# A change to a kernel

A Trainium2 kernel in raw Bass. Each change is traced through the code before it is run; then its result is given, and at the end why.

## The inputs

From the reference program:

~~~python
kernel_name = 'mk_gnn_preln_d1_gnn_r64_586c95'
~~~

The reference program's inputs, by name, type and shape:

~~~text
x: float32 [100000, 160]
src: int32 [25000]
dst: int32 [25000]
edge_attr_3: float32 [25000, 3]
edge_attr_64: float32 [25000, 64]
L0_gnn_W_skip0: float32 [64, 96]
L0_gnn_W_skip1: float32 [32, 32]
L0_gnn_W_nl0: float32 [64, 64]
L0_gnn_W_nl1: float32 [32, 32]
L0_gnn_W_fc1: float32 [64, 64]
L0_gnn_W_fc2: float32 [64, 224]
L0_gnn_W_out_s: float32 [96, 96]
L0_gnn_W_out_v: float32 [128, 32]
~~~

## The kernel

This version passes the check below. Parts that the changes do not touch are left out, as marked.

~~~python
from contextlib import ExitStack
import concourse.bass as bass
from concourse import mybir
ALU = mybir.AluOpType
ACT = mybir.ActivationFunctionType
F32 = mybir.dt.float32
F16 = mybir.dt.float16
BF16 = mybir.dt.bfloat16
I32 = mybir.dt.int32
AX_X = mybir.AxisListType.X
P = 128
EPS = 1e-5
def gnn_layer(nc, x, src, dst, edge_vec, edge_feat_t, w_skip0, w_skip1, w_nl0, w_nl1,
              w_fc1, w_fc2, w_out_s, w_out_v, out):
    N, F = x.shape
    S = w_skip0.shape[0]
    V = w_skip1.shape[0]
    SG = w_skip0.shape[1]
    W = w_fc2.shape[1]
    Z = SG + 3 * V
    assert (S, V, F, SG, W) == (64, 32, 160, 96, 224)
    ET, NT = src.shape
    GE = 4
    NG = NT // GE
    EF = w_fc1.shape[0]
    assert NT % GE == 0
    G = 8
    MN = P * G
    NM = -(-N // MN)
    LAST_P = (N - (NM - 1) * MN) // G
    assert N % G == 0
    BPM = G // 2
    NB = NM * BPM
    CAP = P // 2
    BR, BLOCK, BATCH = 20, 10, 5
# ... lines 36 to 38 left out
    LOCAL, NODE = Z, Z + 1
    TU = SG + 6 * V
    TS = 256
    messages = nc.dram_tensor("messages", (1 + ET * NT, MW), F32).ap()
    with ExitStack() as ctx:
        def sb(name, shape, dt=F32):
            return ctx.enter_context(nc.sbuf_tensor(name, shape, dt))
        def sem(name):
            return ctx.enter_context(nc.semaphore(name))
# ... lines 48 to 56 left out
        neg_half = sb("neg_half", [P, G])
# ... lines 58 to 90 left out
        wsk_a = sb("wsk_a", [P, SG + 2 * V])
        wsk_z = sb("wsk_z", [P, 4 * V])
        wnl_a = sb("wnl_a", [P, S + 2 * V])
# ... lines 94 to 96 left out
        wo_s = sb("wo_s", [S + V, SG])
        wo_v = sb("wo_v", [P, 2 * V])
        wo_u = sb("wo_u", [P, 2 * V])
# ... lines 100 to 102 left out
        both = sb("both", [ET, 2, BATCH])
# ... lines 104 to 109 left out
        msg = sb("msg", [ET, 2, GE, Z + V])
# ... lines 111 to 113 left out
        U, XU = 4, 8
        LV = 16
        SEED = 1597463007.0
        xb = sb("xb", [P, XU, G, F])
        n_stat = sb("n_stat", [P, 2, U * G, 6])
        n_sum = sb("n_sum", [P, 2, 5, U * G])
        n_seed = sb("n_seed", [P, 2, U * G], I32)
        n_step = sb("n_step", [P, 2, 2, U * G])
        n_rstd = sb("n_rstd", [P, 2, U * G])
        n_bias = sb("n_bias", [P, 2, U * G])
        nn = sb("nn", [P, 2, 2, F, 4])
        with ExitStack() as msg_ctx:
# ... lines 126 to 128 left out
            xg = sb_msg("xg", [P, D, GE, F])
# ... lines 130 to 134 left out
            hn = sb_msg("hn", [ET, 2, F, GE])
# ... lines 136 to 141 left out
            w4xv = sb_msg("w4xv", [ET, GE, 3, V])
            cr_a = sb_msg("cr_a", [ET, GE, 3, V])
            cr_b = sb_msg("cr_b", [ET, GE, 3, V])
            tpt = sb_msg("tpt", [P, 2, 3 * ET])
        RC = 10
        NC = NT // RC
        CREDIT = 2 * RC
        again = sb("again", [ET, 2, RC, MW])
        rel = sb("rel", [ET, 2, RC])
        macro_base = sb("macro_base", [ET, 1])
        iota_key = sb("iota_key", [ET, MN])
        key_hot = sb("key_hot", [ET, 2, MN])
        slot_m = sb("slot_m", [P, U, BPM], I32)
# ... lines 155 to 161 stand in the diff
        s_w = sem("s_w")
        s_clr = sem("s_clr")
        s_const = sem("s_const")
        s_gp_steps = sem("s_gp_steps")
        s_dve_steps = sem("s_dve_steps")
        s_tab = sem("s_tab")
        s_sqrt = sem("s_sqrt")
        s_wready = sem("s_wready")
        s_row0 = sem("s_row0")
        s_held = sem("s_held")
        b_hot = sem("b_hot")
        b_pre = sem("b_pre")
        b_rank = sem("b_rank")
# ... lines 175 to 208 left out
        e_w4xv = sem("e_w4xv")
        e_gp = sem("e_gp")
        e_tp = sem("e_tp")
        e_tt = sem("e_tt")
        e_ttsb = sem("e_ttsb")
        e_m = sem("e_m")
        e_msb = sem("e_msb")
        e_st = [sem("e_st0"), sem("e_st1")]
        class Nodes:
            def __init__(self, name):
                self.x = [sem(f"{name}_x{u}") for u in range(XU)]
                self.idx = sem(f"{name}_idx")
                self.g = [sem(f"{name}_g{u}") for u in range(U)]
# ... lines 222 to 232 stand in the diff
        FIRST, SECOND, OPEN, ROUNDS = "first", "second", "open", "rounds"
        main = Nodes("n")
        redo = Nodes("r")
        r_iota = sem("r_iota")
        r_key = sem("r_key")
        r_m = [sem("r_m0"), sem("r_m1")]
        r_rel = sem("r_rel")
        r_base = sem("r_base")
        r_used = sem("r_used")
        weight_loads = [(wfc2[0:EF, :], w_fc2), (wfc2[EF:2 * EF, :], w_fc2)]
        for j in range(2):
            part = slice(EF * j, EF * j + EF)
            weight_loads.append((wfc1[part, part], w_fc1))
        weight_loads += [(wo_s[:, :], w_out_s), (wo_u[S:2 * S, V:2 * V], w_out_v[0:S, :]),
                         (wo_u[0:2 * V, 0:V], w_out_v[S:S + 2 * V, :]),
                         (wsk_a[0:S, 0:SG], w_skip0), (wnl_a[0:S, 0:S], w_nl0)]
        for j in range(2):
            weight_loads.append((wo_v[2 * V * j:2 * V * j + 2 * V, V * j:V * j + V], w_out_v[S:S + 2 * V, :]))
            rows = slice(S + V * j, S + V * j + V)
            weight_loads += [(wsk_a[rows, SG + V * j:SG + V * j + V], w_skip1),
                             (wnl_a[rows, S + V * j:S + V * j + V], w_nl1)]
        for j in range(4):
            cols = slice(V * j, V * j + V)
            weight_loads += [(wsk_z[j:P:4, cols], w_skip1), (wnl_z[j:P:4, cols], w_nl1)]
        def wait(eng, s, value):
            if not (isinstance(value, int) and value <= 0):
                eng.wait_ge(s, value)
        def earlier(q, b, depth, per):
            return q // depth * per if isinstance(q, int) else (q - b) * (per // depth)
# ... lines 262 to 286 left out
        def macros(eng, body):
            full = (NM - 4 - XU) // XU
            for i in range(XU):
                body(i, i % XU)
            with eng.Fori(0, full) as r:
                for u in range(XU):
                    body(XU * r + (XU + u), u)
            for i in range(XU + XU * full, NM):
                body(i, i % XU)
        def macro_exists(i):
            return not isinstance(i, int) or 0 <= i < NM
        with ExitStack() as psum_ctx:
# ... lines 299 to 306 left out
            p_x = bank[2][0:ET, :].rearrange("p (t c) -> p t c", c=TS)[:, :, 0:F]
            p_m = bank[3][0:ET, 0:2 * (V + Z)].rearrange("p (t c) -> p t c", c=V + Z)
# ... lines 309 to 312 left out
            f_x = bank[3][0:ET, :].rearrange("p (t c) -> p t c", c=TS)[:, :, 0:F]
            q_t = [bank[h][:, 0:5 * P] for h in range(2)]
            q_z = [bank[2 + h][:, :].rearrange("p (t c) -> p t c", c=TS) for h in range(2)]
            block = psum_ctx.enter_context(nc.Block())
            @block.sync
            def _(sp):
# ... lines 319 to 330 left out
                def load_f(q, c):
                    wait(sp, e_h1, q - 1)
# ... lines 333 to 339 left out
                def nodes(n, every, parts=(FIRST, SECOND, OPEN, ROUNDS)):
                    def load_x(i, u):
                        rows = x[bass.ds(i * MN, MN), :].rearrange("(p g) f -> p g f", g=G)
                        sp.dma_start(xb[:, u, :, :], rows).then_inc(n.x[u], 16)
                    def load_last(u):
                        rows = x[(NM - 1) * MN:N, :].rearrange("(p g) f -> p g f", g=G)
                        sp.dma_start(xb[0:LAST_P, u, :, :], rows).then_inc(n.x[u], 16)
                    def store_o(i, u):
                        sp.wait_ge(n.res, i + 1)
                        if isinstance(i, int) and i == NM - 1:
                            rows = out[(NM - 1) * MN:N, :].rearrange("(p g) f -> p g f", g=G)
                            sp.dma_start(rows, ob[0:LAST_P, u % U, :, :]).then_inc(n.st[u % U], 16)
                        else:
                            rows = out[bass.ds(i * MN, MN), :].rearrange("(p g) f -> p g f", g=G)
                            sp.dma_start(rows, ob[:, u % U, :, :]).then_inc(n.st[u % U], 16)
                    if OPEN in parts:
                        for i in range(XU):
# ... lines 357 to 359 left out
                    def round_n(i, u):
                        if macro_exists(i - 1):
                            store_o(i - 1, (u + 7) % XU)
                        if isinstance(i, int) and i + 7 == NM - 1:
                            load_last((u + 7) % XU)
                        elif macro_exists(i + 7) and macro_exists(i - 1):
                            load_x(i + 7, (u + 7) % XU)
                        if every:
# ... lines 368 to 374 left out
                    store_o(NM - 1, (NM - 1) % XU)
                    for u in range(U):
                        sp.wait_ge(n.st[u], 16 * len(range(u, NM, U)))
# ... lines 378 to 384 left out
            def _(pool):
# ... lines 386 to 400 left out
                def gathers(q, b, tiles=range(GE)):
                    wait(pool, e_norm, q - D + 1)
# ... lines 403 to 413 left out
                def tile_b(t, k, q):
                    if k % BATCH == BATCH - 1:
# ... lines 416 to 419 left out
                        wait(pool, b_slot, (BR - BR // BATCH) * (q - 1) + k - k // BATCH)
# ... lines 421 to 423 left out
                        pool.tensor_tensor(evens[:, b, :], both[:, b, :], rounder[:], ALU.add).then_inc(b_split, 1)
                        pool.wait_ge(b_share, 2 * n + 1)
                        pool.tensor_tensor(share[:, b, :], share[:, b, :], first_slot[:, tiles], ALU.add).then_inc(b_share, 1)
# ... lines 427 to 432 left out
                        pool.tensor_tensor(slot[:, first:k + 1], evens[:, b, :], share[:, b, :], ALU.add).then_inc(b_dec, 1)
                        r = k % BLOCK
                        wait(pool, b_tab, t - BLOCK + 1)
# ... lines 436 to 447 left out
                def round_e(q, b):
# ... lines 449 to 452 left out
                    if within(q - 1):
# ... lines 454 to 456 left out
                        wait(pool, e_tp, p)
                        pool.tensor_tensor(cr_a[:, :, 0:2, :], w4xv[:, :, 1:3, :],
                                           h[:, :, 2:4].unsqueeze(3).to_broadcast((ET, GE, 2, V)), ALU.mult)
                        pool.tensor_tensor(cr_a[:, :, 2, :], w4xv[:, :, 0, :],
                                           h[:, :, 1:2].to_broadcast((ET, GE, V)), ALU.mult).then_inc(e_gp, 1)
                def nodes(n, every):
                    def fetch(i, u):
                        m = u % U
                        wait(pool, n.z, 2 * (i - U) + 2)
# ... lines 466 to 471 left out
                    if not every:
                        fetch(0, 0)
                        fetch(1, 1)
                    def round_n(i, u):
                        if macro_exists(i + 2) and not every:
                            fetch(i + 2, (u + 2) % XU)
# ... lines 478 to 485 left out
                with pool.If(pool.value_load(most_i[0:1, 0:1]) > CAP):
                    pool.iota(iota_i[:], pattern=[[1, 4], [G, P]], base=0, channel_multiplier=0).then_inc(r_iota, 1)
                    nodes(redo, True)
            @block.vector
            def _(dve):
# ... lines 491 to 495 left out
                for t in (wfc1, wo_v, wo_u, wsk_a, wsk_z, wnl_a, wnl_z, row0, zeros_w):
                    last = dve.memset(t[:], 0.0)
                link(last)
# ... lines 499 to 503 left out
                def rows_of(q, b):
                    wait(dve, e_x[b], earlier(q, b, D, 64))
# ... lines 506 to 515 left out
                link(dve.tensor_tensor(tmp_a[:], tmp_a[:], tmp_b[:], ALU.add))
                dve.tensor_tensor(bin_of[:], tmp_a[:], tmp_c[:], ALU.add)
                link(dve.tensor_scalar(tmp_b[:], src_i[:], 1, 1, ALU.logical_shift_right, ALU.bitwise_and))
                link(dve.tensor_copy(odd[:], tmp_b[:]))
                link(dve.tensor_scalar(weight[:], odd[:], W_ODD - W_EVEN, W_EVEN, ALU.mult, ALU.add))
                def layer_norm(rows, stat, sums, chain, base, done):
                    for t in range(rows.shape[1]):
                        last = dve.bn_stats(stat[:, t, :], rows[:, t, :])
                    last.then_inc(chain, 1)
                    dve.wait_ge(chain, base + 1)
                    dve.tensor_tensor(sums[:, 0, :], stat[:, :, 1], stat[:, :, 4], ALU.subtract)
                    dve.tensor_tensor(sums[:, 1, :], stat[:, :, 2], stat[:, :, 5], ALU.add)
                    dve.tensor_tensor(sums[:, 2, :], stat[:, :, 1], stat[:, :, 4], ALU.add).then_inc(chain, 1)
                    dve.wait_ge(chain, base + 2)
                    dve.tensor_tensor(sums[:, 3, :], sums[:, 0, :], sums[:, 0, :], ALU.mult)
                    dve.tensor_scalar(sums[:, 1, :], sums[:, 1, :], 1.0 / F, EPS, ALU.mult, ALU.add).then_inc(chain, 1)
                    dve.wait_ge(chain, base + 3)
                    dve.scalar_tensor_tensor(out=sums[:, 4, :], in0=sums[:, 3, :], scalar=0.25,
                                             in1=sums[:, 1, :], op0=ALU.mult, op1=ALU.add).then_inc(done, 1)
# ... lines 535 to 540 left out
                def stats_e(q, b):
                    dve.wait_ge(e_x[b], earlier(q, b, D, 64) + 64)
                    wait(dve, e_norm, q - D + 1)
# ... lines 544 to 546 left out
                def bins_of(t, k):
                    wait(dve, b_tab, t - BR + 1)
# ... lines 549 to 554 left out
                dve.tensor_scalar(unit[:], odd[:], 1.0 / W_ODD / W_EVEN - W_EVEN ** -2, W_EVEN ** -2, ALU.mult, ALU.add)
                dve.tensor_scalar(unit_odd[:], odd[:], SHARE / W_ODD / W_EVEN, None, ALU.mult)
                dve.tensor_scalar(sign[:], odd[:], -SHARE - 1.0, 1.0, ALU.mult, ALU.add)
# ... lines 558 to 561 left out
                link(dve.tensor_scalar(unit_of_slot[:], unit_of_slot[:], 1.0 / W_ODD - 1.0 / W_EVEN, 1.0 / W_EVEN,
                                       ALU.mult, ALU.add))
                link(dve.tensor_tensor(vec_sq[:], vec[:], vec[:], ALU.mult))
                link(dve.tensor_tensor(vec_d2[:], vec_sq[:, :, 0], vec_sq[:, :, 1], ALU.add))
                dve.tensor_tensor(vec_d2[:], vec_d2[:], vec_sq[:, :, 2], ALU.add).then_inc(s_tab, 1)
# ... lines 567 to 569 left out
                def tile_b(t, k, q):
                    if k % BLOCK == 3 and not (isinstance(t, int) and t < BR):
# ... lines 572 to 574 left out
                        dve.scalar_tensor_tensor(out=empty[:, r, :], in0=p_tab[r], scalar=0.0, in1=empty[:, r, :],
                                                 op0=ALU.is_equal, op1=ALU.add).then_inc(b_empty, 1)
                    wait(dve, b_rank, t - 1)
                    wait(dve, b_dec, BR // BATCH * q + k // BATCH + 1 - BR // BATCH)
                    dve.wait_ge(b_pre, t + 1)
                    dve.tensor_tensor_reduce(out=rank_junk[:, k % 2, :], in0=bin_hot[:, k, :], in1=p_cnt[k % 2], scale=1.0,
                                             scalar=0.0, op0=ALU.mult, op1=ALU.add,
# ... lines 582 to 586 left out
                    if isinstance(t, int) and t == BLOCK + BATCH:
                        stats_e(1, 1)
                    if isinstance(t, int) and t == BR - 1:
                        shift_e(0, 0)
                edge_tiles(dve, tile_b)
                dve.wait_ge(s_sqrt, 1)
                link(dve.reciprocal(vec_r[:], vec_r[:]))
                link(dve.tensor_tensor(vec_n[:, 0, :], vec_r[:], vec_d2[:], ALU.mult))
                link(dve.tensor_tensor(vec_n[:, 1, :], vec_n[:, 0, :], vec_r[:], ALU.mult))
                link(dve.tensor_scalar(vec_n[:, 0, :], vec_n[:, 1, :], -0.5, 1.5, ALU.mult, ALU.add))
                link(dve.tensor_tensor(vec_r[:], vec_r[:], vec_n[:, 0, :], ALU.mult))
                link(dve.tensor_tensor(hat[:, :, 0:3], vec[:], vec_r[:, :].unsqueeze(2).to_broadcast((ET, NT, 3)), ALU.mult))
                dve.tensor_copy(hat[:, :, 3], hat[:, :, 0]).then_inc(s_tab, 1)
# ... lines 600 to 612 stand in the diff
                dve.wait_ge(b_rows_sb, 1)
                for r in range(2):
                    dve.scalar_tensor_tensor(out=empty[:, r, :], in0=p_tab[r], scalar=0.0, in1=empty[:, r, :],
                                             op0=ALU.is_gt, op1=ALU.mult).then_inc(b_free, 1)
                def table():
                    dve.wait_ge(b_free, 3)
                    for r in range(2):
                        last = dve.scalar_tensor_tensor(out=tab_row[:, r, :], in0=empty[:, r, :], scalar=2.0 * BLOCK * ET,
                                                        in1=tab_row[:, r, :], op0=ALU.mult, op1=ALU.add)
                    last.then_inc(b_table, 1)
                    dve.wait_ge(b_table, 1)
                    dve.tensor_tensor(empty[:, 0, :], tab_row[:, 0, :], tab_row[:, 1, :], ALU.add).then_inc(b_table, 1)
                    dve.tensor_scalar(rest[:], whole[:], ROUND, None, ALU.add).then_inc(b_most, 1)
# ... lines 626 to 640 left out
                def products(p, c):
                    first = isinstance(p, int) and p == 0
                    rows = f_x if first else p_x
                    row_s, row_v = rows[:, :, 0:S], rows[:, :, S:F].rearrange("p t (i k) -> p t i k", i=3)
                    w = w_sb[:, c, :, :]
                    h3 = hat[:, bass.ds(p * GE, GE), 0:3].unsqueeze(3)
# ... lines 647 to 649 left out
                    wait(dve, e_gp, p)
                    wait(dve, e_tp, p)
                    wait(dve, e_tt, GE * (p - 1))
                    dve.tensor_tensor(w4xv[:], w[:, :, W - V:W].unsqueeze(2).to_broadcast((ET, GE, 3, V)),
                                      row_v, ALU.mult).then_inc(e_w4xv, 1)
                    dve.tensor_tensor(xvh[:], h3.to_broadcast((ET, GE, 3, V)), row_v, ALU.mult).then_inc(e_dot, 1)
                    parts = tp[:, c, :, SG:SG + 6 * V].rearrange("p t (i k) -> p t i k", i=3)
                    dve.tensor_tensor(tp[:, c, :, :].rearrange("p t (j k) -> p t j k", j=2)[:, :, :, 0:S],
                                      w[:, :, 0:2 * S].rearrange("p t (j k) -> p t j k", j=2),
                                      row_s.unsqueeze(2).to_broadcast((ET, GE, 2, S)), ALU.mult)
                    dve.tensor_tensor(parts[:, :, :, 0:V],
                                      w[:, :, 2 * S:2 * S + V].unsqueeze(2).to_broadcast((ET, GE, 3, V)),
                                      row_v, ALU.mult).then_inc(e_px, 1)
                    dve.wait_ge(e_dot, 3 * p + 1)
                    dve.tensor_tensor(dot[:, 0, :, :], xvh[:, :, 0, :], xvh[:, :, 1, :], ALU.add).then_inc(e_dot, 1)
                    dve.wait_ge(e_w4xv, p + 1)
                    dve.tensor_tensor(cr_b[:, :, 0, :], w4xv[:, :, 2, :], h[:, :, 1:2].to_broadcast((ET, GE, V)), ALU.mult)
                    dve.wait_ge(e_dot, 3 * p + 2)
                    dve.tensor_tensor(dot[:, 1, :, :], dot[:, 0, :, :], xvh[:, :, 2, :], ALU.add).then_inc(e_dot, 1)
                    dve.tensor_tensor(cr_b[:, :, 1:3, :], w4xv[:, :, 0:2, :],
                                      h[:, :, 2:4].unsqueeze(3).to_broadcast((ET, GE, 2, V)), ALU.mult).then_inc(e_cross, 1)
                    dve.wait_ge(e_dot, 3 * p + 3)
                    dve.tensor_tensor(tp[:, c, :, S:S + V], dot[:, 1, :, :],
                                      w[:, :, 2 * S + V:2 * S + 2 * V], ALU.mult)
# ... lines 674 to 677 left out
                def complete(p, c):
                    h3 = hat[:, bass.ds(p * GE, GE), 0:3].unsqueeze(3).to_broadcast((ET, GE, 3, V))
                    v = msg[:, c, :, SG:Z].rearrange("p t (i k) -> p t i k", i=3)
                    dve.wait_ge(e_msb, 2 * p + 2)
                    wait(dve, e_fix, p)
                    dve.tensor_tensor(hu[:], msg[:, c, :, Z:Z + V].unsqueeze(2).to_broadcast((ET, GE, 3, V)), h3,
                                      ALU.mult).then_inc(e_hu, 1)
                    dve.wait_ge(e_hu, p + 1)
                    dve.tensor_tensor(v, v, hu[:], ALU.add)
# ... lines 687 to 704 left out
                def nodes(n, every, parts=(FIRST, SECOND, OPEN, ROUNDS)):
                    def stats_n(i, u, first=0, last=G):
                        if first == 0:
                            dve.wait_ge(n.x[u], earlier(i, u, XU, 16) + 16)
                        for g in range(first, last):
                            done = dve.bn_stats(n_stat[:, u // U, u % U * G + g, :], xb[:, u, g, :])
                        if last == G and (u % U == U - 1 or isinstance(i, int) and i == NM - 1):
# ... lines 712 to 714 left out
                    def spread(i, u):
# ... lines 716 to 719 left out
                        dve.tensor_tensor(sums[:, 1, :], stat[:, :, 2], stat[:, :, 5], ALU.add)
                        dve.tensor_tensor(sums[:, 2, :], stat[:, :, 1], stat[:, :, 4], ALU.add).then_inc(n.root, 1)
                    def squares(i, u):
# ... lines 723 to 726 left out
                        dve.tensor_scalar(sums[:, 1, :], sums[:, 1, :], 1.0 / F, EPS, ALU.mult, ALU.add).then_inc(n.root, 1)
                    def variance(i, u):
# ... lines 729 to 731 left out
                        dve.scalar_tensor_tensor(out=sums[:, 4, :], in0=sums[:, 3, :], scalar=0.25, in1=sums[:, 1, :],
                                                 op0=ALU.mult, op1=ALU.add).then_inc(n.root, 1)
# ... lines 734 to 738 left out
                    def seed(i, u):
                        b, base = u // U, level(i, u)
                        wait(dve, n.norm, 2 * (i - U))
                        dve.wait_ge(n.root, base + 5)
                        dve.tensor_scalar(n_rstd[:, b, :].bitcast(I32), n_seed[:, b, :], -1.0, SEED, ALU.mult,
                                          ALU.add).then_inc(n.root, 2)
                    def root_a(i, u, k):
                        b, base = u // U, level(i, u) + 3 * k
                        y = n_rstd[:, b, :]
# ... lines 748 to 754 left out
                    def root_c(i, u, k):
                        b, base = u // U, level(i, u) + 3 * k
                        y = n_rstd[:, b, :]
                        dve.wait_ge(n.root, base + 9)
                        dve.scalar_tensor_tensor(out=y, in0=n_step[:, b, 1, :], scalar=1.5, in1=y,
                                                 op0=ALU.add, op1=ALU.mult).then_inc(n.root, 1)
                    def shift_n(i, u):
                        b, base = u // U, level(i, u)
                        dve.wait_ge(n.root, base + 16)
                        shift(n_bias[:, b, :], n_sum[:, b, :, :], n_rstd[:, b, :]).then_inc(n.ln, U)
                    def hot_n(i, u, half):
                        m = u % U
                        if half == 0:
                            dve.wait_ge(n.g[m], earlier(i, m, U, 64) + 64)
                            wait(dve, n.z, 2 * (i - 2) + 2)
                        bins = slice(2 * half, 2 * half + 2)
                        made = dve.tensor_tensor(hot[:, u % 2, bins, :], iota_local[:].unsqueeze(1).to_broadcast((P, 2, P)),
                                                 mg[:, m, bins, LOCAL:LOCAL + 1].to_broadcast((P, 2, P)), ALU.is_equal)
                        if half == 1:
                            made.then_inc(n.hot, 1)
                    def gate(i, u, h):
                        if h == 0:
                            wait(dve, n.st[u % U], earlier(i, u % U, U, 16))
# ... lines 778 to 788 stand in the diff
                        dve.tensor_tensor(o, o, xb[:, u, :, :], ALU.add).then_inc(n.res, 1)
                    def places(i):
                        def chunk(k, b):
                            c = i * NC + k
                            dve.wait_ge(r_m[b], (c + (2 if b == 0 else 1)) // 2 * 16 if isinstance(c, int)
                                        else (c + (2 if b == 0 else 1)) * 8)
                            dve.tensor_scalar(rel[:, b, :], again[:, b, :, NODE], macro_base[:, :], None,
                                              ALU.subtract).then_inc(r_rel, 1)
                            dve.wait_ge(r_rel, c + 1)
                            for t in range(RC):
                                m = c * RC + t
                                dve.wait_ge(r_used, m - 1 + CREDIT)
                                dve.tensor_scalar(key_hot[:, t % 2, :], iota_key[:], rel[:, b, t:t + 1], None,
                                                  ALU.is_equal).then_inc(n.hot, 1)
# ... lines 803 to 808 stand in the diff
                    if SECOND in parts:
                        stats_n(2, 2)
                        stats_n(3, 3)
                        spread(0, 0)
                        stats_n(4, 4, 0, 4)
                        squares(0, 0)
                        stats_n(4, 4, 4, 6)
                        variance(0, 0)
                        stats_n(4, 4, 6, 7)
                        halve(0, 0)
                        stats_n(4, 4, 7, 8)
                        seed(0, 0)
                        stats_n(5, 5, 0, 1)
                        for k in range(3):
                            root_a(0, 0, k)
                            stats_n(5, 5, 2 * k + 1, 2 * k + 2)
                            root_b(0, 0, k)
# ... lines 826 to 831 stand in the diff
                        stats_n(7, 7)
                    if ROUNDS not in parts:
                        return
                    if not every:
                        hot_n(0, 0, 0)
                        hot_n(0, 0, 1)
                    def round_n(i, u):
                        before, after = (u + 7) % XU, (u + 1) % XU
                        j, w = i + 2, (u + 2) % XU
                        extract = u % U == 2 and macro_exists(j)
                        s, v = i + 6, (u + 6) % XU
                        measure = macro_exists(s) and macro_exists(i - 2)
                        if macro_exists(i - 1):
# ... lines 845 to 850 stand in the diff
                            residual(i - 1, before)
                        if extract:
                            variance(j, w)
                        if macro_exists(i + 1) and not every:
                            hot_n(i + 1, after, 0)
                            if extract:
                                halve(j, w)
                            hot_n(i + 1, after, 1)
                        elif extract:
                            halve(j, w)
                        if extract:
                            seed(j, w)
                            if measure:
# ... lines 864 to 889 left out
                        if every:
# ... lines 891 to 895 left out
                    gate(NM - 1, (NM - 1) % XU, 1)
                    residual(NM - 1, (NM - 1) % XU)
# ... lines 898 to 900 left out
                with dve.If(dve.value_load(most_i[0:1, 0:1]) > CAP):
                    dve.wait_ge(r_iota, 1)
                    for g in range(2):
                        dve.tensor_scalar(iota_key[:, 512 * g:512 * g + 512], iota_i[0:ET, :], float(4 * g), None, ALU.add)
# ... lines 905 to 908 left out
            def _(act):
                act.wait_ge(s_tab, 1)
                act.activation(vec_r[:], vec_d2[:], ACT.Sqrt).then_inc(s_sqrt, 1)
                def norm_e(q, b, tiles):
                    act.wait_ge(e_ln, q + 1)
                    wait(act, e_t, q - 1)
                    for t in tiles:
                        last = act.activation(hn[:, b % 2, :, t], xg[0:ET, b, t, :], ACT.Relu,
                                              bias=e_bias[:, b, t:t + 1], scale=e_rstd[:, b, t:t + 1])
                    if GE - 1 in tiles:
                        last.then_inc(e_norm, 1)
                act.wait_ge(b_const, 1)
                def tile_b(t, k, q):
                    if k % BATCH < BATCH - 1:
                        done, s = (BR - BR // BATCH) * q + k - k // BATCH, (k - k // BATCH) % 2
                        act.wait_ge(b_dec, BR // BATCH * q + k // BATCH + 1)
                        act.activation(off_slot[:, s, :], iota_slot[0:ET, :], ACT.Abs, bias=slot[:, k:k + 1],
                                       scale=-1.0).then_inc(b_off, 1)
                        wait(act, b_tab, t - BLOCK + 1)
                        act.wait_ge(b_off, done + 1)
                        r = k % BLOCK
                        act.activation(slot_v[:, r, :], off_slot[:, s, :], ACT.Relu, bias=row_no[:, r:r + 1],
                                       scale=neg_row[:, r:r + 1]).then_inc(b_slot, 1)
# ... lines 932 to 944 left out
                for r in range(2):
                    last = act.activation(tab_row[:, r, :], p_tab[r], ACT.Copy, scale=unit_of_slot[:, 0:1])
                last.then_inc(b_rows_sb, 1)
                def round_e(q, b):
                    c = b % 2
                    first = isinstance(q, int) and q == 0
                    def take(t):
                        p = q - 2
                        if within(p):
                            act.wait_ge(e_tt, GE * p + t + 1)
                            wait(act, e_m, GE * p + t - 1)
                            act.activation(tpt[:, t % 2, :], p_tt, ACT.Copy).then_inc(e_ttsb, 1)
                    def put(p, c, j):
                        if within(p):
                            act.wait_ge(e_m, GE * p + 2 * j + 2)
                            if j == 0:
                                wait(act, e_st[c], earlier(p, c, 2, 16))
                            act.activation(msg[:, c, 2 * j:2 * j + 2, :], p_m, ACT.Copy).then_inc(e_msb, 1)
                    if within(q) and not first:
                        act.wait_ge(e_t, q + 1)
                        wait(act, e_xs, q - 1)
# ... lines 966 to 968 left out
                    if within(q) and not first:
                        act.wait_ge(e_h1, q + 1)
                        wait(act, e_w, q)
# ... lines 972 to 974 left out
                        norm_e(q + 1, (b + 1) % D, range(0, 2))
                    take(2)
                    put(q - 2, c, 0)
                    if within(q + 1):
                        norm_e(q + 1, (b + 1) % D, range(2, 4))
                    take(3)
                    if within(q) and not first:
                        act.wait_ge(e_w, q + 1)
                        wait(act, e_tp, q - 1)
                        act.activation(w_sb[:, c, :, :], p_w, ACT.Copy).then_inc(e_wsb, 1)
                    if isinstance(q, int) and q == NG + 2:
                        nodes(main, False, (OPEN,))
                def nodes(n, every, parts=(FIRST, SECOND, OPEN, ROUNDS)):
# ... lines 988 to 994 stand in the diff
                        last.then_inc(n.norm, 1)
                    def evacuate(i, h):
# ... lines 997 to 1006 stand in the diff
                        act.activation(slot_m[:, m, :], slots_i[:, bass.ds(i * BPM, BPM)], ACT.Copy).then_inc(n.idx, 1)
                    if OPEN in parts:
                        norm(0, 0, 0)
                        norm(0, 0, 1)
                        if not every:
                            act.wait_ge(b_fin, 1)
                            for i in range(U):
                                rows_of(i, i)
                    if ROUNDS not in parts:
                        return
# ... lines 1017 to 1034 stand in the diff
                with act.If(act.value_load(most_i[0:1, 0:1]) > CAP):
                    nodes(redo, True)
            @block.tensor
            def _(pe):
                pe.wait_ge(b_hot, 1)
                for o in (*p_cnt, *p_tab):
                    pe.matmul(o, zeros_h[0:ET, 0:o.shape[0]], zeros_h[0:ET, :], start=True, stop=False,
                              skip_group_check=True)
                def count(k, tri, of, stop=False):
                    return pe.matmul(p_cnt[k % 2], tri[:], bin_hot[:, of % BR, :], start=False, stop=stop,
                                     skip_group_check=True)
                def table(t, k, q):
                    if k % BLOCK == 0:
                        wait(pe, b_empty, 2 * q + k // BLOCK - 1)
# ... lines 1049 to 1053 left out
                    pe.matmul(p_tab[k // BLOCK % 2], slot_v[:, k % BLOCK, :], bin_hot[:, k, :], start=False, stop=closing,
                              skip_group_check=True).then_inc(b_tab, 1)
                idt = ident[0:ET, 0:ET]
                def turn_first():
# ... lines 1058 to 1060 left out
                    pe.transpose(f_t[:, GE, :], hn[:, 0, P:F, :], idt).then_inc(e_t, 1)
# ... lines 1062 to 1066 left out
                def weights_first():
                    pe.wait_ge(e_hid, 1)
                    for t in (0, 2, 1, 3):
                        part = slice(EF * (t // 2), EF * (t // 2) + EF)
                        last = pe.matmul(f_w[:, t, :], hid[part, t % 2 * ET:(t % 2 + 1) * ET], wfc2[part, :],
                                         start=True, stop=True)
                    last.then_inc(e_w, 1)
# ... lines 1074 to 1076 left out
                def rows(to, c):
                    for t in range(GE):
                        pe.matmul(to[:, t, 0:P], ht[:, c, t, :], wnl_a[:],
                                  start=(t % 2 == 0), stop=True, skip_group_check=True)
                        if t % 2 == 1:
                            j = t // 2
                            last = pe.matmul(to[:, 2 * j:2 * j + 2, P:F], ht[:, c, GE, :],
                                             wnl_z[:, 2 * V * j:2 * V * j + 2 * V],
                                             start=False, stop=True, skip_group_check=True)
                    return last
# ... lines 1087 to 1111 left out
                TURN = (0, SG, SG + P)
                def turn_rows(q, c):
                    pe.wait_ge(e_norm, q + 1)
                    wait(pe, e_ht, q)
                    wait(pe, e_hid, q)
                    for t in range(GE):
                        pe.transpose(p_t[:, t, :], hn[:, c, 0:P, t], idt)
                    pe.transpose(p_t[:, GE, :], hn[:, c, P:F, :], idt).then_inc(e_t, 1)
                def round_e(q, b):
                    p, c = q - 2, b % 2
                    first = isinstance(q, int) and q == 0
                    def turn(t, p=p, c=c):
# ... lines 1124 to 1127 left out
                        wait(pe, e_ttsb, GE * p + t)
                        for i in range(3):
                            last = pe.transpose(p_tt[:, i * ET:(i + 1) * ET], tp[:, c, t, TURN[i]:TURN[i] + P], idt)
                        last.then_inc(e_tt, 1)
                    def project(t):
# ... lines 1133 to 1137 left out
                        if t % 2 == 0:
                            wait(pe, e_msb, 2 * p + t // 2)
                        a = tpt[:, t % 2, :]
                        pe.matmul(p_m[:, t % 2, 0:SG], a[0:SG, 0:ET], wo_s[:], start=(t % 2 == 0), stop=True,
                                  skip_group_check=True)
                        pe.matmul(p_m[:, t % 2, SG:SG + 2 * V], a[:, ET:2 * ET], wo_v[:], start=False, stop=True,
                                  skip_group_check=True)
                        last = pe.matmul(p_m[:, t % 2, SG + 2 * V:Z + V], a[:, 2 * ET:3 * ET], wo_u[:],
                                         start=False, stop=True, skip_group_check=True)
                        last.then_inc(e_m, 1)
                    def weights(tiles):
                        if not within(q) or first:
                            return
                        if 0 in tiles:
                            pe.wait_ge(e_hid, q + 1)
                            wait(pe, e_wsb, q)
                        for t in tiles:
                            part = slice(EF * (t // 2), EF * (t // 2) + EF)
                            last = pe.matmul(p_w[:, t, :], hid[part, t % 2 * ET:(t % 2 + 1) * ET], wfc2[part, :],
                                             start=True, stop=True)
                        if GE - 1 in tiles:
                            last.then_inc(e_w, 1)
                    if within(q) and not first:
                        pe.wait_ge(e_f[c], earlier(q, c, 2, 16) + 16)
# ... lines 1162 to 1167 left out
                    project(1)
                    weights((1, 3))
                    turn(3)
                    project(2)
                    if within(q + 1):
                        turn_rows(q + 1, 1 - c)
                    project(3)
                    turn(0, p + 1, 1 - c)
                    if within(q) and not first:
                        wait(pe, e_px, q)
                        rows(p_x, c).then_inc(e_xs, 1)
                groups(pe, round_e)
                pe.wait_ge(e_msb, 2 * NG)
# ... lines 1181 to 1186 stand in the diff
                        pe.transpose(q_t[h][:, 4 * P:5 * P], nn[:, u % 2, h, P:F, :], ident[:]).then_inc(n.t, 1)
                    def skip(i, h):
# ... lines 1189 to 1202 stand in the diff
                            slots = slice(CAP * (t // 2), CAP * (t // 2) + CAP)
                            pair = 2 * h + t % 2
                            last = pe.matmul(q_z[h][:, t, 0:Z], hot[slots, u % 2, pair, :], mg[slots, u % U, pair, 0:Z],
                                             start=False, stop=True, skip_group_check=True)
                        last.then_inc(n.z, 1)
                    def add_every(i):
                        def chunk(k, b):
                            for t in range(RC):
                                pe.wait_ge(n.hot, (i * NC + k) * RC + t + 1)
                                for g in range(G):
                                    last = pe.matmul(q_z[g // 4][:, g % 4, 0:Z], key_hot[:, t % 2, g * P:g * P + P],
                                                     again[:, b, t, 0:Z], start=False, stop=True, skip_group_check=True)
                                last.then_inc(r_used, 1)
                        chunks(pe, chunk)
                        for h in range(2):
                            pe.matmul(q_z[h][:, 0, 0:Z], zeros_w[:], again[:, 0, 0, 0:Z], start=False, stop=True,
                                      skip_group_check=True).then_inc(n.z, 1)
                    turn(0, 0, 0)
                    def round_n(i, u):
                        turn(i, u, 1)
                        skip(i, 0)
                        if not every:
                            add(i, u, 0)
                        if macro_exists(i + 1):
                            turn(i + 1, (u + 1) % XU, 0)
                        skip(i, 1)
                        if every:
                            add_every(i)
                        else:
                            add(i, u, 1)
# ... lines 1233 to 1271 left out
~~~

## The check

Each version is built for the chip and then run in the instruction-level simulator with its race detector on. The run must end, and the outputs must be finite and agree with the reference within bounds. A version can fail by a data race, a semaphore race, a deadlock, NaN or inf, wrong values, a read of memory that it has not written, or a refusal by the build. The simulator fills memory that was never written with NaN and refuses most reads of bytes that still belong to an earlier tile.

## Change 1, to the kernel above

~~~diff
--- before.py
+++ after.py
@@ -155,7 +155,7 @@
         mg = sb("mg", [P, U, BPM, MW])
         hot = sb("hot", [P, 2, BPM, P])
         nt = sb("nt", [P, 2, 5 * P])
-        sg = sb("sg", [P, 2, 4, SG])
+        sg = sb("sg", [P, 2, 4, V])
         ob = sb("ob", [P, U, G, F])
         s_in = sem("s_in")
         s_pad = sem("s_pad")
@@ -222,11 +222,14 @@
                 self.root = sem(f"{name}_root")
                 self.ln = sem(f"{name}_ln")
                 self.norm = sem(f"{name}_norm")
+                self.norm_d = sem(f"{name}_norm_d")
                 self.t = sem(f"{name}_t")
                 self.ht = sem(f"{name}_ht")
                 self.hot = sem(f"{name}_hot")
+                self.cross = sem(f"{name}_cross")
                 self.z = sem(f"{name}_z")
                 self.sg = sem(f"{name}_sg")
+                self.fs = sem(f"{name}_fs")
                 self.mul = sem(f"{name}_mul")
                 self.res = sem(f"{name}_res")
                 self.st = [sem(f"{name}_st{u}") for u in range(U)]
@@ -600,13 +603,15 @@
                 dve.wait_ge(s_tab, 2)
                 dve.wait_ge(s_w, 16 * len(weight_loads))
                 dve.tensor_scalar(wo_s[:], wo_s[:], 1.0 / 32.0, None, ALU.mult)
-                dve.tensor_scalar(wo_u[S:2 * S, :], wo_u[S:2 * S, :], 3.0 ** 0.5 / 32.0, None, ALU.mult)
-                dve.tensor_scalar(wo_u[0:V, :], wo_u[0:V, :], 1.0 / 32.0, None, ALU.mult)
-                dve.tensor_scalar(wo_u[V:2 * V, :], wo_u[V:2 * V, :], 1.5 ** 0.5 / 32.0, None, ALU.mult)
+                dve.tensor_scalar(wo_u[S:2 * S, :], wo_u[S:2 * S, :], 3.0 ** 0.5 / 64.0, None, ALU.mult)
+                dve.tensor_scalar(wo_u[0:V, :], wo_u[0:V, :], 1.0 / 64.0, None, ALU.mult)
+                dve.tensor_scalar(wo_u[V:2 * V, :], wo_u[V:2 * V, :], 1.5 ** 0.5 / 64.0, None, ALU.mult)
                 for j in range(2):
                     same, cross = slice(2 * V * j, 2 * V * j + V), slice(2 * V * j + V, 2 * V * j + 2 * V)
-                    dve.tensor_scalar(wo_v[same, :], wo_v[same, :], 1.0 / 32.0, None, ALU.mult)
-                    last = dve.tensor_scalar(wo_v[cross, :], wo_v[cross, :], 1.5 ** 0.5 / 32.0, None, ALU.mult)
+                    dve.tensor_scalar(wo_v[same, :], wo_v[same, :], 1.0 / 64.0, None, ALU.mult)
+                    last = dve.tensor_scalar(wo_v[cross, :], wo_v[cross, :], 1.5 ** 0.5 / 64.0, None, ALU.mult)
+                dve.tensor_scalar(wsk_a[:, SG:F], wsk_a[:, SG:F], 0.5, None, ALU.mult)
+                last = dve.tensor_scalar(wsk_z[:], wsk_z[:], 0.5, None, ALU.mult)
                 last.then_inc(s_wready, 1)
                 dve.wait_ge(b_tab, NT)
                 dve.tensor_scalar(whole[:], p_cnt[(NT - 1) % 2], 1.0 / W_EVEN, None, ALU.mult).then_inc(b_free, 1)
@@ -778,11 +783,12 @@
                         dve.wait_ge(n.sg, 2 * i + h + 1)
                         z = q_z[h]
                         o = ob[:, u % U, 4 * h:4 * h + 4, :]
-                        dve.tensor_tensor(o[:, :, 0:S], z[:, :, 0:S], sg[:, h, :, 0:S], ALU.mult)
-                        dve.tensor_tensor(o[:, :, S:F].rearrange("p t (i k) -> p t i k", i=3),
-                                          z[:, :, SG:Z].rearrange("p t (i k) -> p t i k", i=3),
-                                          sg[:, h, :, S:SG].unsqueeze(2).to_broadcast((P, 4, 3, V)),
-                                          ALU.mult).then_inc(n.mul, 1)
+                        dve.wait_ge(n.fs, 2 * i + h + 1)
+                        for j in range(3):
+                            part = slice(SG + V * j, SG + V * j + V)
+                            last = dve.scalar_tensor_tensor(out=o[:, :, S + V * j:S + V * j + V], in0=sg[:, h, :, :], scalar=1.0,
+                                                            in1=z[:, :, part], op0=ALU.add, op1=ALU.mult)
+                        last.then_inc(n.mul, 1)
                     def residual(i, u):
                         dve.wait_ge(n.mul, 2 * i + 2)
                         o = ob[:, u % U, :, :]
@@ -803,6 +809,12 @@
                         chunks(dve, chunk)
                         dve.tensor_scalar(macro_base[:], macro_base[:], float(MN), None, ALU.add).then_inc(r_base, 1)
                         dve.wait_ge(r_base, i + 1)
+                    def norm_last(i, u):
+                        wait(dve, n.t, 2 * (i - 2) + 1)
+                        dve.wait_ge(n.ln, i - u % U + U)
+                        c = u % U * G + 3
+                        dve.tensor_scalar(nn[:, u % 2, 0, :, 3], xb[:, u, 3, :], n_rstd[:, u // U, c:c + 1],
+                                          n_bias[:, u // U, c:c + 1], ALU.mult, ALU.add).then_inc(n.norm_d, 1)
                     if FIRST in parts:
                         stats_n(0, 0)
                         stats_n(1, 1)
@@ -826,6 +838,7 @@
                             stats_n(5, 5, 2 * k + 2, 2 * k + 3)
                             root_c(0, 0, k)
                         shift_n(0, 0)
+                        norm_last(0, 0)
                         stats_n(5, 5, 7, 8)
                     if OPEN in parts:
                         stats_n(6, 6)
@@ -845,6 +858,8 @@
                             gate(i - 1, before, 1)
                         if extract:
                             spread(j, w)
+                        if macro_exists(i + 1):
+                            norm_last(i + 1, after)
                         if extract:
                             squares(j, w)
                         if macro_exists(i - 1):
@@ -988,7 +1003,7 @@
                     def norm(i, u, h):
                         act.wait_ge(n.ln, i - u % U + U)
                         wait(act, n.t, 2 * (i - 2) + h + 1)
-                        for g in range(4 * h, 4 * h + 4):
+                        for g in range(4 * h, 4 * h + 3 + h):
                             c = u % U * G + g
                             last = act.activation(nn[:, u % 2, h, :, g % 4], xb[:, u, g, :], ACT.Relu,
                                                   bias=n_bias[:, u // U, c:c + 1], scale=n_rstd[:, u // U, c:c + 1])
@@ -997,10 +1012,13 @@
                         act.wait_ge(n.t, 2 * i + h + 1)
                         wait(act, n.z, 2 * i + h - 1)
                         act.activation(nt[:, h, :], q_t[h], ACT.Relu).then_inc(n.ht, 1)
-                    def sigmoids(i, h):
+                    def gates(i, u, h):
+                        if h == 0:
+                            wait(act, n.st[u % U], earlier(i, u % U, U, 16))
                         act.wait_ge(n.z, 2 * i + h + 1)
                         wait(act, n.mul, 2 * i + h - 1)
-                        act.activation(sg[:, h, :, :], q_z[h][:, :, 0:SG], ACT.Sigmoid).then_inc(n.sg, 1)
+                        act.activation(sg[:, h, :, :], q_z[h][:, :, S:SG], ACT.Tanh, scale=0.5).then_inc(n.sg, 1)
+                        act.activation(ob[:, u % U, 4 * h:4 * h + 4, 0:S], q_z[h][:, :, 0:S], ACT.Silu).then_inc(n.fs, 1)
                     def rows_of(i, u):
                         m = u % U
                         wait(act, n.g[m], earlier(i, m, U, 64))
@@ -1017,18 +1035,18 @@
                     evacuate(0, 0)
                     def round_n(i, u):
                         if macro_exists(i - 1):
-                            sigmoids(i - 1, 1)
+                            gates(i - 1, (u + 7) % XU, 1)
                         evacuate(i, 1)
                         if macro_exists(i + 1):
                             norm(i + 1, (u + 1) % XU, 0)
-                        sigmoids(i, 0)
+                        gates(i, u, 0)
                         if macro_exists(i + 1):
                             evacuate(i + 1, 0)
                             norm(i + 1, (u + 1) % XU, 1)
                         if macro_exists(i + 4) and not every:
                             rows_of(i + 4, (u + 4) % XU)
                     macros(act, round_n)
-                    sigmoids(NM - 1, 1)
+                    gates(NM - 1, (NM - 1) % XU, 1)
                 groups(act, round_e)
                 nodes(main, False, (ROUNDS,))
                 act.wait_ge(b_fin, 1)
@@ -1181,6 +1199,8 @@
                 def nodes(n, every):
                     def turn(i, u, h):
                         pe.wait_ge(n.norm, 2 * i + h + 1)
+                        if h == 0:
+                            pe.wait_ge(n.norm_d, i + 1)
                         wait(pe, n.ht, 2 * i + h - 1)
                         for t in range(4):
                             pe.transpose(q_t[h][:, t * P:(t + 1) * P], nn[:, u % 2, h, 0:P, t], ident[:])
@@ -1189,14 +1209,25 @@
                         z = q_z[h]
                         pe.wait_ge(n.ht, 2 * i + h + 1)
                         wait(pe, n.mul, 2 * i + h - 1)
-                        for t in range(4):
-                            pe.matmul(z[:, t, 0:F], nt[:, h, t * P:(t + 1) * P], wsk_a[:], start=(t % 2 == 0),
-                                      stop=False, skip_group_check=True)
-                            if t % 2 == 1:
-                                j = t // 2
-                                pe.matmul(z[:, 2 * j:2 * j + 2, F:Z], nt[:, h, 4 * P:5 * P],
-                                          wsk_z[:, 2 * V * j:2 * V * j + 2 * V],
-                                          start=False, stop=every, skip_group_check=True)
+                        def scalars(t, start):
+                            return pe.matmul(z[:, t, 0:SG], nt[0:S, h, t * P:(t + 1) * P], wsk_a[0:S, 0:SG],
+                                      start=start, stop=False, skip_group_check=True)
+                        def vectors(t, start):
+                            pe.matmul(z[:, t, SG:F], nt[S:P, h, t * P:(t + 1) * P], wsk_a[S:P, SG:F],
+                                      start=start, stop=False, skip_group_check=True)
+                        vectors(0, True)
+                        scalars(2, True)
+                        vectors(1, False)
+                        scalars(3, False).then_inc(n.cross, 1)
+                        for j in range(2):
+                            pe.matmul(z[:, 2 * j:2 * j + 2, F:Z], nt[:, h, 4 * P:5 * P],
+                                      wsk_z[:, 2 * V * j:2 * V * j + 2 * V], start=False, stop=every,
+                                      skip_group_check=True)
+                        pe.wait_ge(n.cross, 2 * i + h + 1)
+                        scalars(0, False)
+                        vectors(2, False)
+                        scalars(1, False)
+                        vectors(3, False)
                     def add(i, u, h):
                         pe.wait_ge(n.hot, i + 1)
                         for t in (0, 2, 1, 3):
~~~

### Trace

1. The diff, hunk by hunk.
- `sg` shrinks from `[P, 2, 4, SG]` to `[P, 2, 4, V]`.
- New semaphores `norm_d`, `cross`, `fs` in `Nodes`, for `main` and `redo`: six more.
- DVE weight preparation: `wo_u`, `wo_v` factors go from /32 to /64; `wsk_a[:, SG:F]` and `wsk_z` are halved before `s_wready`.
- DVE `gate`: the scalar multiply goes; a wait on `n.fs`; three `scalar_tensor_tensor` write `o[:, :, S:F]` from `sg` and `z`.
- New DVE `norm_last` writes `nn[:, u % 2, 0, :, 3]`, increments `n.norm_d`.
- Call `norm_last(0, 0)` in SECOND.
- Call `norm_last(i + 1, after)` in DVE `round_n`.
- ACT `norm`: h=0 covers g=0..2, h=1 covers g=4..7.
- ACT `sigmoids` becomes `gates`: waits `n.st`, Tanh into `sg`, Silu into `ob[..., 0:S]`, increments `n.sg`, `n.fs`.
- ACT call sites pass `u`.
- PE `turn`, h=0, waits `n.norm_d >= i + 1`.
- PE `skip` splits into `scalars` and `vectors`, with `n.cross`.

2. Arithmetic. Is the gate unchanged? sigmoid(g) = (1 + tanh(g/2))/2, so (sg + 1) · z_v needs z_v halved. The skip part is halved through `wsk_a[:, SG:F]` and `wsk_z`; the message part through `wo_v` and `wo_u`, which `project` uses only for columns `SG:Z + V`, including the `hu` term. `wo_s` stays at /32 and `wsk_a[0:S, 0:SG]` is untouched, so columns 0:96 keep full scale. Silu(z) equals z · sigmoid(z). The values agree.

3. New weight instructions. Both follow `dve.wait_ge(s_w, ...)`, touch tensors no neighbouring DVE instruction touches, and the increment of `s_wready` moves to the final one. The earlier memsets end in `link(last)`. No hazard arises.

4. Does `norm_last` lose the Relu? ACT applied Relu in `norm`; DVE writes x·rstd + bias only. `evacuate` runs `act.activation(nt[:, h, :], q_t[h], ACT.Relu)` on all five transposed blocks, including the `nn[..., P:F, :]` block, so token 3 gets its Relu there. Both pointer scalars are fp32 in SBUF.

5. Ordering of `norm_last`. It overwrites `nn[:, u % 2, 0, :, 3]`, last read by `turn(i - 2, h=0)`, whose increment brings `n.t` to 2(i-2)+1; the wait matches: i=2 waits 1, i=9 waits 15, i=0 and 1 skip. `n.ln >= i - u % U + U` is 4 for i=0..3 and 8 for i=4..7. For i=4 the call is in round 3, and `shift_n` for macro 4 belongs to `extract` in round 2; its call line is left out, but `extract` is false in round 3. That wait also orders the same-engine read of `n_rstd` and `n_bias`, and through the statistics chain the load of `xb`. `norm_d` counts one per macro: macro 0 in SECOND, macros 1..NM-1 in rounds 0..NM-2. The reload of `xb[u]` follows `store_o`, which waits `n.res`, later on DVE. ACT writes columns 0..2 of the last axis, DVE column 3: disjoint elements.

6. A cycle? DVE round i calls `norm_last(i + 1)` after `gate(i - 1, ·, 1)`. PE needs it at `turn(i + 1, 0)` in its round i; the DVE wait is on `turn(i - 1, 0)`, done in PE round i-2. `gate(i - 1, 1)` needs `n.z = 2i`, from PE round i-1. `gates(i, 0)` waits for the store of macro i-4, which SP issues in round i-3 after `n.res`. Every dependency points backwards. `turn(0, 0, 0)` needs `norm_last(0, 0)` from SECOND, which also holds the `shift_n` ACT already needed.

7. `ob` and `sg`. ACT writes `ob[:, m, 4h:4h+4, 0:S]` after `n.st[m] >= earlier(i, m, U, 16)`: i=4 gives 16, i=9 gives 32; h=1 follows on the same engine after that wait. For symbolic i, (i - m) · 4 gives the same numbers. `residual` waits `n.mul >= 2i + 2`, and each `gate` waits `n.fs >= 2i + h + 1`, so both Silu writes precede it. The overwrite of `sg[:, h]` waits `n.mul >= 2i + h - 1`. All closed.

8. PSUM readers. Silu on ACT reads `q_z[h]` after the Tanh; a DVE read at once would be two engines on one bank, which the Trainium skill, "PSUM — Partial Sum Buffer", calls a collision even between reads. `dve.wait_ge(n.fs, 2 * i + h + 1)` precedes the DVE reads and closes it. PE's next `skip` waits `n.mul`, which now implies `n.fs`. Each `scalar_tensor_tensor` has one PSUM input and three-dimensional operands.

9. Geometry of `q_z[h]`. With TS=256 fp32 and t=0..3 it spans 1024 columns, so t=0,1 lie in one 2 KiB bank (A) and t=2,3 in the next (B); the allocation lines are left out, and the old `start=(t % 2 == 0)` fits this split.

10. Written-bits. `vectors(0, True)` clears A, `scalars(2, True)` clears B, each on all 128 partitions. Every later matmul in `skip` addresses its own columns: t=0 96:160, t=1 96:160, 160:192 for both, then 0:96 for t=0 and t=1 in A; the mirror in B. Each finds clear bits and overwrites; `add` then accumulates on 0:192. No second `start=True` hits either bank.

11. Row tiles. `scalars` uses rows 0:64, `vectors` rows 64:128 with `wsk_a[S:P, SG:F]` starting on the same partition 64. The Trainium skill, "PSUM — Partial Sum Buffer", says different row tiles must not write one bank together. First four: high rows to A, low to B, high to A, low to B: separate banks. Last four: low to A, high to B. Between them `pe.wait_ge(n.cross, 2 * i + h + 1)` waits for `scalars(3)`; PE order is skip(0,0)=1, skip(0,1)=2, skip(1,0)=3, matching. The Trainium skill, "TensorE: Matmul & The Clock Gate", states that matmuls complete in program order, so this one increment covers `vectors(1)` too.

12. Remaining row-tile neighbours. The two `wsk_z` matmuls use all 128 rows, sharing row groups with the half tiles before and after them; they are not disjoint row tiles. `add` follows directly with order (0, 2, 1, 3) and `slots` rows 0:64 for t=0,1 (bank A) and 64:128 for t=2,3 (bank B). That is the same assignment as the last four of `skip`, so A sees only low rows and B only high rows until `n.z`. With `every`, `skip(i, 0)` and `skip(i, 1)` use different `q_z[h]`.

13. Build limits. `sg` shrinks. Six semaphores are added; the total cannot be formed because declarations are left out. Tanh and Silu may cost table loads, which affects time only.

14. Forecast. No fault follows from the printed lines. The riskiest new access is `scalars(0, False)` writing bank A from rows 0:64 after `vectors(1, False)` wrote it from rows 64:128; `pe.wait_ge(n.cross, 2 * i + h + 1)` closes it. Next is the full-row `wsk_z` matmul beside half-row tiles in step 12. The version should pass.

Verdict before the run: it passes the check (chance of passing: 77 in 100).

### Result

The version passed the check.

## Why change 1 passed

A near version failed with a data race:

~~~text
PsumBankConflict: PSUM bank conflict (core 0): PE WRITE(bank2) and the earlier PE WRITE(bank2) both use PSUM bank 4, partitions 0-31, and nothing orders them: the earlier instruction is PE instruction #2816 and engine PE is only synchronized with PE instructions through #2808. PSUM collision: two Tensor Engine matmuls from different row tiles (stationary operands at SBUF partitions 64 and 0, tiling mode 64x128) write the same PSUM bank quadrant (partitions 0-127 and 0-127) without ordering. The PE array runs different row tiles of one tiling mode concurrently; on trn2 this is NRT error 1004 (PSUM_COLLISION) at 4 or more fp32 columns per matmul and silently wrong sums at 1-2 columns.
[cut]
~~~

From that version to this one:

~~~diff
--- before.py
+++ after.py
@@ -227,4 +227,5 @@
                 self.ht = sem(f"{name}_ht")
                 self.hot = sem(f"{name}_hot")
+                self.cross = sem(f"{name}_cross")
                 self.z = sem(f"{name}_z")
                 self.sg = sem(f"{name}_sg")
@@ -1210,5 +1211,5 @@
                         wait(pe, n.mul, 2 * i + h - 1)
                         def scalars(t, start):
-                            pe.matmul(z[:, t, 0:SG], nt[0:S, h, t * P:(t + 1) * P], wsk_a[0:S, 0:SG],
+                            return pe.matmul(z[:, t, 0:SG], nt[0:S, h, t * P:(t + 1) * P], wsk_a[0:S, 0:SG],
                                       start=start, stop=False, skip_group_check=True)
                         def vectors(t, start):
@@ -1218,9 +1219,10 @@
                         scalars(2, True)
                         vectors(1, False)
-                        scalars(3, False)
+                        scalars(3, False).then_inc(n.cross, 1)
                         for j in range(2):
                             pe.matmul(z[:, 2 * j:2 * j + 2, F:Z], nt[:, h, 4 * P:5 * P],
                                       wsk_z[:, 2 * V * j:2 * V * j + 2 * V], start=False, stop=every,
                                       skip_group_check=True)
+                        pe.wait_ge(n.cross, 2 * i + h + 1)
                         scalars(0, False)
                         vectors(2, False)
~~~

The riskiest place is PE `skip`. `scalars` takes its operands from partitions 0:64 and `vectors` from 64:128, so they are different row tiles. With TS=256 fp32, t=0,1 of `q_z[h]` share one 2 KiB bank and t=2,3 the next. The first four matmuls send high rows to the first bank and low rows to the second; the last four swap them. The rule is the one cited in step 11: different row tiles must not write one bank at once, and software has to order them.

The near version lacked that order. Its message reports two PE writes to PSUM bank 4, stationary operands at partitions 64 and 0, tiling mode 64x128. It names no source lines; the pair is likely `scalars(0, False)` and an earlier `vectors(0, True)` or `vectors(1, False)`. The two full-row `wsk_z` matmuls stood between them there too and did not count as ordering.

This version adds `scalars(3, False).then_inc(n.cross, 1)` and `pe.wait_ge(n.cross, 2 * i + h + 1)`, which counts 1, 2, 3 for skip(0,0), skip(0,1), skip(1,0). As cited in step 11, matmuls complete in program order, so that increment also covers `vectors(1, False)`. The kernel before the change needed no such wait: every matmul in its `skip` used all 128 rows.

The trace in hindsight. Step 11 decided it, and the near version's message matches the hazard it named. Step 5 rested on the left-out call of `shift_n`, step 9 on the left-out bank allocation, step 13 on left-out semaphore declarations; step 2 compared the values with the earlier, passing version, since the reference is not printed. The pass settles the semaphore total, the values and the placement of `shift_n`. It shows that the checker accepts full-row `wsk_z` matmuls beside half-row tiles (step 12); on a chip that is not run.

To carry over. When a full-row matmul is split into half-row matmuls, list the bank and row tile of each one in issue order. Where a bank passes from one row tile to the other, check for an explicit drain or a PE wait that proves the earlier tile's last write complete, directly (an increment attached to a matmul at or after that write) or through another engine that waited for such an increment.
